# A change to a kernel

A Trainium2 kernel in raw Bass. Each change is traced through the code before it is run; then its result is given, and at the end why.

## The inputs

From the reference program:

~~~python
kernel_name = 'mk_lm_tower_d1_tok_ids1024_r4_8f4f24'
~~~

The reference program's inputs, by name, type and shape:

~~~text
x: int32 [16, 512]
L0_tok_emb: float32 [8000, 256]
L0_attn_key: float32 [512, 2, 256]
L0_attn_value: float32 [512, 2, 256]
L0_attn_mag_q: float32 []
L0_attn_dir_q: float32 [256, 256]
L0_attn_A_q: float32 [8, 256]
L0_attn_B_q: float32 [256, 8]
L0_attn_bias_q: float32 [256]
L0_attn_mag_v: float32 []
L0_attn_dir_v: float32 [256, 256]
L0_attn_A_v: float32 [8, 256]
L0_attn_B_v: float32 [256, 8]
L0_attn_bias_v: float32 [256]
L0_attn_k_w: float32 [256, 256]
L0_attn_k_b: float32 [256]
L0_attn_out_w: float32 [256, 256]
L0_attn_out_b: float32 [256]
L0_ffn_gw1: float32 [64, 256]
L0_ffn_gb1: float32 [64]
L0_ffn_gw2: float32 [8, 64]
L0_ffn_gb2: float32 [8]
L0_ffn_qWm: float32 [256, 256]
L0_ffn_qU: float32 [8, 256, 16]
L0_ffn_qS: float32 [8, 16]
L0_ffn_qV: float32 [8, 16, 256]
L0_ffn_qb: float32 [256]
L0_ffn_kWm: float32 [256, 256]
L0_ffn_kU: float32 [8, 256, 16]
L0_ffn_kS: float32 [8, 16]
L0_ffn_kV: float32 [8, 16, 256]
L0_ffn_kb: float32 [256]
L0_ffn_vWm: float32 [256, 256]
L0_ffn_vU: float32 [8, 256, 16]
L0_ffn_vS: float32 [8, 16]
L0_ffn_vV: float32 [8, 16, 256]
L0_ffn_vb: float32 [256]
L0_ffn_oWm: float32 [256, 256]
L0_ffn_oU: float32 [8, 256, 16]
L0_ffn_oS: float32 [8, 16]
L0_ffn_oV: float32 [8, 16, 256]
L0_ffn_ob: float32 [256]
~~~

## The kernel

This version passes the check below. Parts that the changes do not touch are left out, as marked.

~~~python
from contextlib import ExitStack
import numpy as np
import concourse.bass as bass
from concourse import mybir
F32, BF16, I32, U32 = mybir.dt.float32, mybir.dt.bfloat16, mybir.dt.int32, mybir.dt.uint32
ALU, ACT, AX = mybir.AluOpType, mybir.ActivationFunctionType, mybir.AxisListType
P = 128
BATCH, SEQ, D = 16, 512, 256
HEADS, HD = 16, 16
EXPERTS, RANK, GATE_H = 8, 16, 64
DORA_R = 8
TOK = 512
NT = TOK // P
ITEMS = BATCH * SEQ // TOK
KC = D // P
GROUPS, GH = 4, 4
SPLIT = 96
MASK0, MAX0, KALL = 96, 104, 106
SCALE = HD ** -0.5
EPS = 1e-5
FAR = 2.0 ** 40
PARTS = dict(q=(0, 0, 0, 1, 1, 2), k=(2, 0, 1, 0, 1, 0))
ROOT_STEPS = 12
NPROB = 8
def have(m):
    return 0 <= m < ITEMS
def weave(a, b):
    keyed = [((i + 0.5) / len(x), j, i, tok) for j, x in enumerate((a, b)) for i, tok in enumerate(x)]
    return [tok for _, _, _, tok in sorted(keyed, key=lambda e: e[:3])]
class Phase:
    def __init__(self, second):
        self.second = second
        self.blocks = 16 if second else 4
        self.steps = self.blocks // 4
        self.bank_of = dict(x="T", m="T", q0="A", k0="B", ct1="A", o0="B", o1="A", wo="B", q1="A", k1="B",
                            ct0="B", v0="A", v1="B", t0="A", t1="B", wq="A", wk="B", wv="A", pl="B")
        self.chain = dict(ms=1, x=1) if second else dict(ms=1, x=1, pns=2, lns=2, nm=1)
        self.use, self.chained = {}, {}
        count = {"T": 0, "A": 0, "B": 0}
        links = 0
        for n in range(-1, ITEMS + 1):
            for tok in self.tokens(n):
                kind, m, x = tok
                if kind in self.bank_of:
                    count[self.bank_of[kind]] += 1
                    self.use[kind, m, x] = count[self.bank_of[kind]]
                if kind == "M" and x[1] == self.blocks - 1:
                    self.chained["ms", m, x[0]] = links
                    links += self.chain["ms"]
                elif kind in self.chain:
                    self.chained[kind, m, x] = links
                    links += self.chain[kind]
    def roots(self, n):
        return [] if self.second else [("nm", n, i) for i in range(ROOT_STEPS)]
    def first_work(self, n, g):
        items, late, roots = [], [], self.roots(n)
        if g == 0:
            if have(n + 1) and n >= 1:
                items.append(("sw", n + 1, 0))
            items.append(("vc", n, 3))
            if n >= 1:
                items += [("ct1", n - 1, 0), ("o0", n - 1, 0), ("o1", n - 1, 0), ("lns", n - 1, 0)]
                late.append(("st", n - 1, 0))
            if have(n + 2):
                late.append(("pa", n + 2, 0))
        if g == 1:
            if have(n + 1):
                items += [("q1", n + 1, 0), ("k1", n + 1, 0), ("qm", n + 1, 1), ("km", n + 1, 1)]
            items = weave(items, ([("pns", n + 2, 0)] if have(n + 2) else []) + roots[:3])
        if g == 2:
            if have(n + 1):
                items += [("sw", n + 1, 1), ("v0", n + 1, 0), ("v1", n + 1, 0)]
            items = weave(items, roots[3:]) + ([("pna", n + 2, 0)] if have(n + 2) else [])
            late += [("rs", n, 0)] + ([("ps", n + 2, 0)] if have(n + 2) else [])
            if have(n + 3):
                late.append(("prep", n + 3, 0))
            late.append(("rb", n, 0))
        if g == 3:
            items.append(("ct0", n, 0))
            if n >= 1:
                items.append(("lna", n - 1, 0))
            if have(n + 2):
                items += [("t0", n + 2, 0), ("t1", n + 2, 0)]
            if n >= 1:
                items.append(("pl", n - 1, 0))
                late.append(("s2", n - 1, 0))
            if have(n + 2):
                items += [(x, n + 2, 0) for x in ("q0", "k0", "qm", "km")]
            if have(n + 1):
                late += [("vc", n + 1, i) for i in range(3)]
            if have(n + 3):
                late.append(("pg", n + 3, 0))
        return items, late
    def second_work(self, n, g):
        items, late = [], []
        if g == 0:
            items.append(("vc", n, 3))
            if have(n + 1):
                items += [(x, n + 1, 0) for x in ("q0", "k0", "qm", "km")]
                late.append(("sw", n + 1, 0))
            if have(n + 2):
                items.insert(0, ("prep", n + 2, 0))
        if g == 1:
            if n >= 1:
                items += [("ct1", n - 1, 0), ("o0", n - 1, 0), ("o1", n - 1, 0)]
                late.append(("st", n - 1, 0))
            items.append(("wo", n, 0))
        if g == 2:
            items.append(("rs", n, 0))
            if have(n + 1):
                items += [("q1", n + 1, 0), ("k1", n + 1, 0), ("qm", n + 1, 1), ("km", n + 1, 1)]
                late.append(("sw", n + 1, 1))
            late.append(("rb", n, 0))
        if g == 3:
            items.append(("ct0", n, 0))
            if have(n + 1):
                items += [("v0", n + 1, 0), ("v1", n + 1, 0)]
                late += [("vc", n + 1, i) for i in range(3)]
            if have(n + 2):
                items += [(x, n + 2, 0) for x in ("t0", "t1", "wq", "wk", "wv")]
        return items, late
    def tokens(self, n):
        if n == -1:
            prepare = lambda m: ([(x, m, 0) for x in ("prep", "pg", "pa", "ps", "pns")] + self.roots(m - 2)
                                 + [(x, m, 0) for x in ("pna", "t0", "t1")]
                                 + [(x, m, 0) for x in ("wq", "wk", "wv") if self.second])
            half = lambda m, c: [(f"q{c}", m, 0), (f"k{c}", m, 0), ("qm", m, c), ("km", m, c), ("sw", m, c)]
            out = prepare(0) + half(0, 0) + half(0, 1) + [("sr", 0, 0), ("sr", 0, 1), ("v0", 0, 0), ("v1", 0, 0)]
            out += [("vc", 0, 0), ("vc", 0, 1), ("vc", 0, 2), ("sr", 0, 2)] + prepare(1)
            if not self.second:
                out += half(1, 0) + [("prep", 2, 0), ("pg", 2, 0)]
            out += [("M", 0, (g, k)) for g in range(2) for k in range(self.blocks)]
            return out + [("m", 0, 0), ("md", 0, 0)]
        if n == ITEMS:
            out = [("pv", n - 1, (3, self.steps - 1)), ("x", n - 1, 3), ("ct1", n - 1, 0), ("o0", n - 1, 0), ("o1", n - 1, 0)]
            if not self.second:
                out += [("lns", n - 1, 0)] + self.roots(n) + [("lna", n - 1, 0), ("pl", n - 1, 0)]
            return out + [("st", n - 1, 0), ("s2", n - 1, 0)]
        out = []
        for g in range(GROUPS):
            ahead = lambda d: (n + (g + d) // 4, (g + d) % 4)
            before = (n, g - 1) if g else (n - 1, 3)
            started = [tok for tok in [("sr", *ahead(3)), ("md", *ahead(1))] if have(tok[1])]
            more, late = self.second_work(n, g) if self.second else self.first_work(n, g)
            turned = [("x", *before)] if have(before[0]) else []
            items = started + more[:1] + turned + more[1:]
            done = 0
            for k in range(self.blocks):
                out.append(("s", n, (g, k)))
                if k % 4 == 1:
                    step = g * self.steps + k // 4 - 1
                    if step >= 0:
                        out.append(("pv", n, (step // self.steps, step % self.steps)))
                    elif n > 0:
                        out.append(("pv", n - 1, (3, self.steps - 1)))
                if have(ahead(2)[0]):
                    out.append(("M", ahead(2)[0], (ahead(2)[1], k)))
                if k == 0 and have(ahead(1)[0]):
                    out.append(("m", *ahead(1)))
                if k >= 1:
                    upto = (k * len(items)) // (self.blocks - 1)
                    out += items[done:upto]
                    done = upto
            out += late
        return out
    def run(self, engine, handlers):
        def emit(template, reg):
            for kind, m, x in self.tokens(template):
                if kind not in handlers:
                    continue
                if reg is None:
                    value = lambda f, m=m: f(m)
                    item = m
                else:
                    def value(f, m=m):
                        a, b = f(m), f(m + 1)
                        assert a > 0 and f(m + ITEMS - 6) == a + (b - a) * (ITEMS - 6), kind
                        return reg * (b - a) + (a - 2 * (b - a)) if b != a else a
                    item = reg + (m - 2) if m != 2 else reg
                if isinstance(x, tuple):
                    handlers[kind](item, value, *x)
                else:
                    handlers[kind](item, value, x)
# ... lines 184 to 190 left out
def tower(nc, ctx, io, out):
    sb = lambda name, shape, dt: ctx.enter_context(nc.sbuf_tensor(name, shape, dt))
    ps = lambda name: ctx.enter_context(nc.psum_tensor(name, [P, 512], F32))
    sem = lambda name: ctx.enter_context(nc.semaphore(name))
    dram = lambda name, shape, dt: nc.dram_tensor(name, shape, dt, kind="Internal").ap()
# ... lines 196 to 216 left out
    W = {a: sb(f"w_{a}", [P, KC, D], F32) for a in "qkvo"}
# ... lines 218 to 245 left out
    def rsqrt_steps(eng, dst, var, tmp, y):
        magic = tmp.bitcast(I32)
        steps = [lambda: eng.tensor_scalar(magic, var.bitcast(I32), 1, None, ALU.logical_shift_right),
                 lambda: eng.tensor_scalar(y.bitcast(I32), magic, -1.0, float(0x5F3759DF), ALU.mult, ALU.add)]
        for i in range(3):
            to = dst if i == 2 else y
            steps += [lambda: eng.tensor_tensor(tmp, y, y, ALU.mult),
                      lambda: eng.scalar_tensor_tensor(out=tmp, in0=tmp, scalar=-0.5, in1=var, op0=ALU.mult, op1=ALU.mult),
                      lambda to=to: eng.scalar_tensor_tensor(out=to, in0=tmp, scalar=1.5, in1=y, op0=ALU.add, op1=ALU.mult)]
        return steps
    s_late = sem("su_late_loads")
    def setup():
# ... lines 258 to 268 left out
        with nc.Block() as block:
            @block.sync
            def _(sp):
                half = lambda w: w.rearrange("(c p) o -> p c o", p=P)
                loads = [(ident[:], io["c_ident"]), (mask_f[:], io["c_mask"])]
                for i, a in enumerate("qv"):
                    loads += [(A_t[a][:], io[f"a_A_{a}"]), (Bt_t[a][:], io[f"a_B_{a}T"]), (W[a][:], half(io[f"a_dir_{a}T"]))]
                    loads.append((mag[:, i:i + 1], io[f"a_mag_{a}"].to_broadcast([P, 1])))
                loads += [(W["k"][:], half(io["a_k_wT"])), (W["o"][:], half(io["a_out_wT"])), (mean_sel[:], io["c_mean"])]
                later = []
                for f, to in (("a", loads), ("f", later)):
                    for a in "qk":
                        to.append((bias_col[f, a][:], io[f"{f}_b{a}"].rearrange("(c p) -> p c", p=P)))
                    for a in "vo":
                        to.append((bias_row[f, a][:], io[f"{f}_b{a}"].rearrange("(a c) -> a c", a=1).to_broadcast([P, D])))
                for i, a in enumerate("qkvo"):
                    later += [(main[a][:], half(io[f"f_{a}WmT"])), (vall[a][:], io[f"f_{a}V"]), (uall[a][:], io[f"f_{a}UT"])]
                    later.append((sall[:, i:i + 1], io[f"f_{a}S"]))
                with nc.allow_non_contiguous_dma(reason="a few hundred bytes of biases"):
                    for to, of in loads:
# ... lines 289 to 301 left out
            def _(pool):
                nc.gpsimd.memset(kstack[MASK0:P], 1.0).then_inc(s_fill, 1)
# ... lines 304 to 306 left out
                def link(ins):
                    links[0] += 1
                    ins.then_inc(s_chain, 1)
                    dve.wait_ge(s_chain, links[0])
# ... lines 311 to 337 left out
            def _(pe):
                pe.wait_ge(s_w, setup.loads)
                for i, a in enumerate("qv"):
                    for c in range(KC):
                        last = nc.tensor.matmul(sc[i][:, c * D:(c + 1) * D], A_t[a][:, c * P:(c + 1) * P], Bt_t[a][:],
                                                start=True, stop=True)
                last.then_inc(s_pe, 1)
                pe.wait_ge(s_set, 2)
                nc.tensor.matmul(mx[0][:, 0:2], ones[:], ssum[:], start=True, stop=True).then_inc(s_pe, 1)
    def attention(second):
        ph = Phase(second)
        NB = ph.blocks
        pre = "f_" if second else "a_"
        fam = "f" if second else "a"
        s = {x: sem(pre + x) for x in (
            "score_ready", "exp_done", "max_ready", "max_done", "max_split", "pv_done", "ctx_copied",
            "qk_high", "qk_rest", "qk_parts", "v_copied", "chain", "xn_ready", "res_ready", "hout_ready",
            "hnew_ready", "uc_ready", "coef_ready", "waits_done", "pe_added")}
        free = {b: sem(f"{pre}bank{b}_free") for b in bank}
# ... lines 357 to 363 left out
        use = lambda kind, x=0: (lambda m: ph.use[kind, m, x])
        uc_order = [(kind[1], m) for n in range(-1, ITEMS + 1) for kind, m, _ in ph.tokens(n) if kind in ("wq", "wk", "wv", "wo")]
        uc_count = lambda m, a: uc_order.index((a, m)) + 1
        def hold(eng, semaphore, count):
            eng.wait_ge(semaphore, count)
            if not isinstance(count, int):
                eng.sem_inc(s["waits_done"])
        def before_use(eng, value, kind, x=0):
            first = value(lambda m: ph.use[kind, m, x] - 1)
            if not (isinstance(first, int) and first == 0):
                eng.wait_ge(free[ph.bank_of[kind]], value(lambda m: ph.use[kind, m, x] - 1))
        def wait_bank(eng, value, kind, x=0):
            eng.wait_ge(ready[ph.bank_of[kind]], value(use(kind, x)))
        with nc.Block() as block:
            @block.tensor
            def _(pe):
                mm = nc.tensor.matmul
                def read_out(value, kind, *operands):
                    for x in operands:
                        if ph.bank_of[x] != ph.bank_of[kind]:
                            pe.wait_ge(free[ph.bank_of[x]], value(use(x)))
                def score(m, value, g, k):
# ... lines 386 to 389 left out
                    block_no = lambda m: slot(m, g) * NB + k
                    if value(block_no) not in (0, 1) if isinstance(m, int) else True:
                        pe.wait_ge(s["exp_done"], value(lambda m: block_no(m) - 1))
                    to = sc[k % 2]
                    if second:
                        last = mm(to[:], kstack[0:KALL, g, j, t * P:(t + 1) * P], qstack[0:KALL, g, j, :], start=True, stop=True)
                    else:
                        for i in range(NT):
                            cols = slice(i * P, (i + 1) * P)
                            last = mm(to[:, cols], kstack[0:KALL, g, j, cols], qstack[0:KALL, g, j, cols], start=True, stop=True)
                    last.then_inc(s["score_ready"], 1)
                def maximum(m, value, g, k):
                    t, j = divmod(k, 4)
                    if k == 0:
                        pe.wait_ge(d_read[g], value(lambda m: 32 * (m + 1)))
                    block_no = lambda m: slot(m, g) * NB + k
                    if not isinstance(m, int) or block_no(m) > 1:
                        pe.wait_ge(s["max_done"], value(lambda m: block_no(m) - 1))
                    to = mx[k % 2]
                    if second:
                        last = mm(to[:], qstack[0:MAX0, g, j, t * P:(t + 1) * P], kstack[0:MAX0, g, j, :], start=True, stop=True)
                    else:
                        for i in range(NT):
                            cols = slice(i * P, (i + 1) * P)
                            last = mm(to[:, cols], qstack[0:MAX0, g, j, cols], kstack[0:MAX0, g, j, cols], start=True, stop=True)
                    last.then_inc(s["max_ready"], 1)
                def values(m, value, g, step):
                    first = lambda m: (slot(m, g) * ph.steps + step) * 4
                    pe.wait_ge(s["exp_done"], value(lambda m: first(m) + 4))
                    if step == 0:
                        pe.wait_ge(s["v_copied"], value(lambda m: slot(m, g) + 1))
                        if not isinstance(m, int) or slot(m, g) > 0:
                            pe.wait_ge(s["ctx_copied"], value(lambda m: slot(m, g)))
                    at = (g * ph.steps + step) * 4 % NPROB
                    for i in range(1 if second else NT):
                        for j in range(GH):
# ... lines 426 to 429 left out
                            else:
                                last = mm(ctxp[32 * j:32 * j + 32, cols], vp[:, i, h, :], prob[:, at + j, cols],
                                          start=True, stop=True)
                    last.then_inc(s["pv_done"], 1)
                def max_rows(m, value, g):
                    before_use(pe, value, "m", g)
                    pe.wait_ge(s["max_split"], value(lambda m: slot(m, g) + 1))
                    rows = bank["T"][0:2 * GH, :].bitcast(BF16)
                    for i in range(NT):
                        last = nc.tensor.transpose(rows[:, i * P:(i + 1) * P], mh[:, i, :, :].rearrange("p a j -> p (a j)"), identb[:])
                    last.then_inc(ready["T"], 1)
                def turn_context(m, value, g):
                    before_use(pe, value, "x", g)
                    pe.wait_ge(s["ctx_copied"], value(lambda m: slot(m, g) + 1))
                    for i in range(NT):
                        last = nc.tensor.transpose(bank["T"][:, i * P:(i + 1) * P], ctxS[:, i * P:(i + 1) * P], ident[:])
                    last.then_inc(ready["T"], 1)
                def turn_normal(c):
                    def f(m, value, _):
                        before_use(pe, value, f"ct{c}")
                        pe.wait_ge(free["T"], value(use("x", 2 * c + 1)))
                        to = bank[ph.bank_of[f"ct{c}"]]
                        for i in range(NT):
                            last = nc.tensor.transpose(to[:, i * P:(i + 1) * P], ctxn[:, i, c * P:(c + 1) * P], ident[:])
                        last.then_inc(ready[ph.bank_of[f"ct{c}"]], 1)
                    return f
                def turn_tokens(c):
                    def f(m, value, _):
                        before_use(pe, value, f"t{c}")
                        if second:
                            pe.wait_ge(d_x, value(lambda m: 16 * (m + 1)))
                        else:
                            pe.wait_ge(s["xn_ready"], value(lambda m: m + 1))
                        to = bank[ph.bank_of[f"t{c}"]]
                        for i in range(NT):
                            last = nc.tensor.transpose(to[:, i * P:(i + 1) * P], xn[:, i, c * P:(c + 1) * P], ident[:])
                        last.then_inc(ready[ph.bank_of[f"t{c}"]], 1)
                    return f
                def project_t(a, c):
                    def f(m, value, _):
                        before_use(pe, value, f"{a}{c}")
                        if c == 0:
                            read_out(value, f"{a}{c}", "t0", "t1", *(["w" + a] if second else []))
                        to = bank[ph.bank_of[f"{a}{c}"]]
                        for kc in range(KC):
                            last = mm(to[:], W[a][:, kc, c * P:(c + 1) * P], hnT[:, kc, :], start=(kc == 0), stop=(kc == KC - 1))
                        last.then_inc(ready[ph.bank_of[f"{a}{c}"]], 1)
                    return f
                def project(kind, a, half, src):
                    def f(m, value, _):
                        before_use(pe, value, kind)
                        if kind == "v0" and second:
                            read_out(value, kind, "wv")
                        if kind == "o0":
                            read_out(value, kind, "ct0", "ct1", *(["wo"] if second else []))
                        to = bank[ph.bank_of[kind]]
                        for i in (2 * half, 2 * half + 1):
                            for kc in range(KC):
                                last = mm(to[:, (i % 2) * D:(i % 2 + 1) * D], src[:, kc, i * P:(i + 1) * P], W[a][:, kc, :],
                                          start=(kc == 0), stop=(kc == KC - 1))
                        last.then_inc(ready[ph.bank_of[kind]], 1)
                    return f
                def experts(a):
                    def f(m, value, _):
                        before_use(pe, value, "w" + a)
                        pe.wait_ge(s["uc_ready"], value(lambda m: uc_count(m, a)))
                        to = bank[ph.bank_of["w" + a]]
                        for c in range(KC):
                            last = mm(to[:, c * D:(c + 1) * D], vall[a][:, c * P:(c + 1) * P], uc[a][:], start=True, stop=True)
                        last.then_inc(ready[ph.bank_of["w" + a]], 1)
                    return f
                def pool_tokens(m, value, _):
                    before_use(pe, value, "pl")
                    pe.wait_ge(s["hnew_ready"], value(lambda m: m + 1))
                    to = bank[ph.bank_of["pl"]]
                    for c in range(KC):
                        for i in range(NT):
                            last = mm(to[:, c * BATCH:(c + 1) * BATCH], hnew[:, i, c * P:(c + 1) * P], mean_sel[:],
                                      start=(i == 0), stop=(i == NT - 1))
                    last.then_inc(ready[ph.bank_of["pl"]], 1)
                ph.run(pe, dict(s=score, M=maximum, pv=values, m=max_rows, x=turn_context, ct0=turn_normal(0), ct1=turn_normal(1),
                                t0=turn_tokens(0), t1=turn_tokens(1), q0=project_t("q", 0), k0=project_t("k", 0),
                                q1=project_t("q", 1), k1=project_t("k", 1), v0=project("v0", "v", 0, hnT), v1=project("v1", "v", 1, hnT),
                                o0=project("o0", "o", 0, ctxT), o1=project("o1", "o", 1, ctxT), wq=experts("q"), wk=experts("k"),
                                wv=experts("v"), wo=experts("o"), pl=pool_tokens))
            @block.scalar
            def _(act):
                def exponent(m, value, g, k):
                    block_no = lambda m: slot(m, g) * NB + k
                    at = (g * NB + k) % NPROB
                    act.wait_ge(s["score_ready"], value(lambda m: block_no(m) + 1))
                    if k % 4 == 0 and (not isinstance(m, int) or block_no(m) >= NPROB):
                        act.wait_ge(s["pv_done"], value(lambda m: block_no(m) // 4 - 1))
                    nc.scalar.activation(prob[:, at, :], sc[k % 2][:], ACT.Exp, scale=SCALE).then_inc(s["exp_done"], 1)
                def copy_context(m, value, g, step):
                    if step != ph.steps - 1:
                        return
                    act.wait_ge(s["pv_done"], value(lambda m: (slot(m, g) + 1) * ph.steps))
                    if not isinstance(m, int) or slot(m, g) > 0:
                        act.wait_ge(ready["T"], value(lambda m: ph.use["x", m, g - 1] if g else ph.use["x", m - 1, 3]))
                    nc.scalar.copy(ctxS[:], ctxp[:]).then_inc(s["ctx_copied"], 1)
                def high_part(a, c):
                    def f(m, value, _):
                        wait_bank(act, value, f"{a}{c}")
                        if not isinstance(m, int) or m > 0:
                            act.wait_ge(d_write[c], value(lambda m: 96 * m))
                        nc.scalar.activation(part[a, c, 0][:], bank[ph.bank_of[f"{a}{c}"]][:], ACT.Identity,
                                             bias=bias_col[fam, a][:, c:c + 1]).then_inc(s["qk_high"], 1)
                    return f
                def max_rows(m, value, g):
                    hold(act, free["T"], value(use("m", g)))
                    for a in range(2):
                        act.dma_start(qstack[MAX0 + a:MAX0 + a + 1, g], mrow[a * GH:(a + 1) * GH, :]).then_inc(d_max[g], 16)
                def middle_part(a):
                    def f(m, value, c):
                        act.wait_ge(free[ph.bank_of[f"{a}{c}"]], value(use(f"{a}{c}")))
                        nc.scalar.copy(part[a, c, 1][:], rest[a][:]).then_inc(s["qk_rest"], 1)
                    return f
                def copy_bank(kind, to):
                    def f(m, value, _):
                        wait_bank(act, value, kind)
                        if kind == "ct0" and (not isinstance(m, int) or m > 0):
                            act.wait_ge(ready[ph.bank_of["o1"]], value(lambda m: ph.use["o1", m - 1, 0]))
                        nc.scalar.copy(to, bank[ph.bank_of[kind]][:]).then_inc(free[ph.bank_of[kind]], 1)
                    return f
                ph.run(act, dict(s=exponent, md=max_rows, pv=copy_context, q0=high_part("q", 0), k0=high_part("k", 0), q1=high_part("q", 1),
                                 k1=high_part("k", 1), qm=middle_part("q"), km=middle_part("k"), t0=copy_bank("t0", hnT[:, 0, :]), t1=copy_bank("t1", hnT[:, 1, :]),
                                 ct0=copy_bank("ct0", ctxT[:, 0, :]), ct1=copy_bank("ct1", ctxT[:, 1, :])))
            piece = {"q0": 1, "k0": 2, "q1": 3, "k1": 4}
            @block.vector
            def _(dve):
                def linker(value, key):
                    done = [0]
                    def link(ins):
                        done[0] += 1
                        ins.then_inc(s["chain"], 1)
                        k = done[0]
                        hold(dve, s["chain"], value(lambda m: ph.chained[key[0], m, key[1]] + k))
                    return link, done
                def maximum(m, value, g, k):
                    t, j = divmod(k, 4)
                    block_no = lambda m: slot(m, g) * NB + k
                    if k == 0 and (not isinstance(m, int) or slot(m, g) > 0):
                        dve.wait_ge(s["max_split"], value(lambda m: slot(m, g)))
                    dve.wait_ge(s["max_ready"], value(lambda m: block_no(m) + 1))
                    if second:
                        ins = nc.vector.tensor_reduce(mf[:, t, j:j + 1], mx[k % 2][:], AX.X, ALU.max, negate=True)
                    else:
                        ins = nc.vector.tensor_reduce(mf[:, :, j], mx[k % 2][:].rearrange("p (i q) -> p i q", i=NT), AX.X, ALU.max, negate=True)
                    ins.then_inc(s["max_done"], 1)
                    if k == NB - 1:
                        link, done = linker(value, ("ms", g))
                        dve.wait_ge(s["max_done"], value(lambda m: block_no(m) + 1))
                        if not isinstance(m, int) or slot(m, g) > 0:
                            dve.wait_ge(ready["T"], value(lambda m: ph.use["m", m, g - 1] if g else ph.use["m", m - 1, 3]))
                        link(nc.vector.tensor_copy(mh[:, :, 0, :], mf[:]))
                        nc.vector.tensor_tensor(mh[:, :, 1, :], mf[:], mh[:, :, 0, :], ALU.subtract).then_inc(s["max_split"], 1)
                        assert done[0] == ph.chain["ms"]
                def max_rows(m, value, g):
                    wait_bank(dve, value, "m", g)
                    if not isinstance(m, int) or slot(m, g) > 0:
                        dve.wait_ge(d_max[(g - 1) % 4], value(lambda m: 32 * (m + 1 if g else m)))
                    nc.vector.tensor_copy(mrow[:], bank["T"][0:2 * GH, :].bitcast(BF16)[:, 0:TOK]).then_inc(free["T"], 1)
                def normalise(m, value, g):
                    link, done = linker(value, ("x", g))
                    wait_bank(dve, value, "x", g)
                    heads = bank["T"][:].rearrange("p (i j e) -> p i j e", i=NT, j=GH)
                    link(nc.vector.reciprocal(rden[:], heads[:, :, :, HD]))
                    if not isinstance(m, int) or m > 0:
                        dve.wait_ge(ready[ph.bank_of[f"ct{g // 2}"]], value(lambda m: ph.use[f"ct{g // 2}", m - 1, 0]))
                    to = ctxn[:, :, g * 64:(g + 1) * 64].rearrange("p i (j e) -> p i j e", j=GH)
                    for i in range(NT):
                        last = nc.vector.tensor_tensor(to[:, i], heads[:, i, :, 0:HD],
                                                       rden[:, i, :].unsqueeze(2).to_broadcast([P, GH, HD]), ALU.mult)
                    last.then_inc(free["T"], 1)
                def rest_part(a, c):
                    kind = f"{a}{c}"
                    def f(m, value, _):
                        dve.wait_ge(s["qk_high"], value(lambda m: 4 * m + piece[kind]))
                        if not isinstance(m, int) or c or m > 0:
                            dve.wait_ge(s["qk_parts"], value(lambda m: 4 * m + piece[kind] - 2))
                        nc.vector.scalar_tensor_tensor(out=rest[a][:], in0=bank[ph.bank_of[kind]][:], scalar=bias_col[fam, a][:, c:c + 1],
                                                       in1=part[a, c, 0][:], op0=ALU.add, op1=ALU.subtract).then_inc(free[ph.bank_of[kind]], 1)
                    return f
                def take_values(kind, half):
                    def f(m, value, _):
                        wait_bank(dve, value, kind)
                        if half == 0 and (not isinstance(m, int) or m > 0):
                            dve.wait_ge(s["v_copied"], value(lambda m: 4 * m))
                        nc.vector.tensor_tensor(vs[:, 2 * half:2 * half + 2, :], bank[ph.bank_of[kind]][:].rearrange("p (i o) -> p i o", i=2),
                                                bias_row[fam, "v"][:].unsqueeze(1).to_broadcast([P, 2, D]), ALU.add).then_inc(free[ph.bank_of[kind]], 1)
                    return f
                def add_residual(kind, half):
                    def f(m, value, _):
                        wait_bank(dve, value, kind)
                        if half == 0:
                            dve.wait_ge(s["res_ready"], value(lambda m: m + 1))
                            if not isinstance(m, int) or m > 0:
                                dve.wait_ge(d_out, value(lambda m: 16 * m))
                        nc.vector.tensor_tensor(hout[:, 2 * half:2 * half + 2, :], bank[ph.bank_of[kind]][:].rearrange("p (i o) -> p i o", i=2),
                                                res[:, 2 * half:2 * half + 2, :], ALU.add).then_inc(free[ph.bank_of[kind]], 1)
                    return f
                def experts(a):
                    kind = "w" + a
                    def f(m, value, _):
                        wait_bank(dve, value, kind)
                        nc.vector.tensor_tensor(W[a][:], bank[ph.bank_of[kind]][:].rearrange("p (c o) -> p c o", c=KC),
                                                main[a][:], ALU.add).then_inc(free[ph.bank_of[kind]], 1)
                    return f
                def statistics(kind, src, at):
                    def f(m, value, _):
                        link, done = linker(value, (kind + "s", 0))
                        if kind == "pn":
                            dve.wait_ge(s["pe_added"], value(lambda m: m + 1))
                        else:
                            dve.wait_ge(free[ph.bank_of["o1"]], value(use("o1")))
                            dve.wait_ge(free[ph.bank_of["o0"]], value(use("o0")))
                        for i in range(NT):
                            ins = nc.vector.bn_stats(stats[kind][:, i, :], src[:, i, :])
                        link(ins)
                        for i in range(NT):
                            ins = nc.vector.bn_aggr(aggr[:, at + i, :], stats[kind][:, i, :])
                        ins.then_inc(s["chain"], 1)
                    return f
                def inverse_root(n, value, i):
                    dve.wait_ge(s["chain"], value(lambda n: ph.chained["nm", n, i - 1] + 1 if i else ph.chained["nm", n, 0]))
                    var = root[:, 3, :]
                    steps = [lambda: nc.vector.tensor_scalar(var, aggr[:, :, 1], EPS, None, ALU.add)]
                    steps += rsqrt_steps(nc.vector, root[:, 0, :], var, root[:, 1, :], root[:, 2, :])
                    assert len(steps) == ROOT_STEPS
                    steps[i]().then_inc(s["chain"], 1)
                def normalise_rows(kind, src, dst, at, done_sem):
                    def f(m, value, _):
                        back = 2 if kind == "pn" else -1
                        dve.wait_ge(s["chain"], value(lambda m: ph.chained["nm", m - back, ROOT_STEPS - 1] + 1))
                        if kind == "pn":
                            if not isinstance(m, int) or m > 0:
                                dve.wait_ge(ready[ph.bank_of["t1"]], value(lambda m: ph.use["t1", m - 1, 0]))
                        elif not isinstance(m, int) or m > 0:
                            dve.wait_ge(d_out2, value(lambda m: 16 * m))
                            dve.wait_ge(ready[ph.bank_of["pl"]], value(lambda m: ph.use["pl", m - 1, 0]))
                        for i in range(NT):
                            ins = nc.vector.tensor_scalar(dst[:, i, :], src[:, i, :], aggr[:, at + i, 0:1], root[:, 0, at + i:at + i + 1],
                                                          ALU.subtract, ALU.mult)
                        ins.then_inc(done_sem, 1)
                    return f
                def pool_tokens(m, value, _):
                    wait_bank(dve, value, "pl")
                    nc.vector.tensor_tensor(pooled[:].rearrange("p c b -> p (c b)"), bank[ph.bank_of["pl"]][:, 0:KC * BATCH],
                                            pooled[:].rearrange("p c b -> p (c b)"), ALU.add).then_inc(free[ph.bank_of["pl"]], 1)
                h = dict(M=maximum, m=max_rows, x=normalise, q0=rest_part("q", 0), k0=rest_part("k", 0), q1=rest_part("q", 1),
                         k1=rest_part("k", 1), v0=take_values("v0", 0), v1=take_values("v1", 1), o0=add_residual("o0", 0),
                         o1=add_residual("o1", 1), wq=experts("q"), wk=experts("k"), wv=experts("v"), wo=experts("o"), pl=pool_tokens)
                if not second:
                    h |= dict(pns=statistics("pn", emb_t, 0), pna=normalise_rows("pn", emb_t, xn, 0, s["xn_ready"]),
                              lns=statistics("ln", hout, NT), lna=normalise_rows("ln", hout, hnew, NT, s["hnew_ready"]),
                              nm=inverse_root)
                ph.run(dve, h)
            @block.gpsimd
            def _(pool):
                def low_part(a):
                    def f(m, value, c):
                        hold(pool, s["qk_rest"], value(lambda m: 4 * m + piece[f"{a}{c}"]))
                        nc.gpsimd.tensor_tensor(part[a, c, 2][:], rest[a][:], part[a, c, 1][:], ALU.subtract).then_inc(s["qk_parts"], 1)
                    return f
                def copy_values(m, value, g):
                    hold(pool, free[ph.bank_of["v1"]], value(use("v1")))
                    if not isinstance(m, int) or m > 0:
                        hold(pool, s["pv_done"], value(lambda m: (slot(m - 1, g) + 1) * ph.steps))
                    for i in range(NT):
                        ins = nc.gpsimd.tensor_copy(vp[:, i, g * GH:(g + 1) * GH, 0:HD],
                                                    vs[:, i, g * 64:(g + 1) * 64].rearrange("p (j e) -> p j e", j=GH))
                    ins.then_inc(s["v_copied"], 1)
                def residual_bias(m, value, _):
                    hold(pool, d_res, value(lambda m: 16 * (m + 1)))
                    nc.gpsimd.tensor_tensor(res[:], res[:], bias_row[fam, "o"][:].unsqueeze(1).to_broadcast([P, NT, D]), ALU.add).then_inc(s["res_ready"], 1)
                def scale_factor(a):
                    def f(m, value, _):
                        if value(lambda m: uc_count(m, a)) != 1 if isinstance(m, int) else True:
                            if not isinstance(m, int) or m > 0:
                                hold(pool, ready[ph.bank_of["w" + a]], value(lambda m: ph.use["w" + a, m - 1, 0]))
                        i = "qkvo".index(a)
                        nc.gpsimd.tensor_copy(coef_b[a][:], coef[:, bass.ds(m, 1), i:i + 1].rearrange("p b x -> p (b x)")).then_inc(s["coef_ready"], 1)
                        hold(pool, s["coef_ready"], value(lambda m: uc_count(m, a)))
                        nc.gpsimd.tensor_scalar(uc[a][:], uall[a][:], coef_b[a][:, 0:1], None, ALU.mult).then_inc(s["uc_ready"], 1)
                    return f
                def embed(m, value, _):
                    hold(pool, d_idx, value(lambda m: 16 * (m + 1)))
                    if not isinstance(m, int) or m > 0:
                        hold(pool, s["xn_ready"], value(lambda m: m))
                        hold(pool, d_h0, value(lambda m: 16 * m))
                    for i in range(NT):
                        pool.indirect_dma_start(out=emb_t[:, i, :], out_offset=None, in_=io["emb"],
                                                in_offset=bass.IndirectOffsetOnAxis(ap=idx_t[:, i:i + 1], axis=0)).then_inc(d_x, 16)
                def add_positions(m, value, _):
                    hold(pool, d_x, value(lambda m: 64 * (m + 1)))
                    hold(pool, d_pe, value(lambda m: 16 * (m + 1)))
                    nc.gpsimd.tensor_tensor(emb_t[:], emb_t[:], pe_t[:], ALU.add).then_inc(s["pe_added"], 1)
                h = dict(qm=low_part("q"), km=low_part("k"), vc=copy_values,
                         rb=residual_bias)
                if second:
                    h |= {"w" + a: scale_factor(a) for a in "qkvo"}
                else:
                    h |= dict(pg=embed, pa=add_positions)
                ph.run(pool, h)
            @block.sync
            def _(sp):
                def write_stack(m, value, c):
                    hold(sp, s["qk_parts"], value(lambda m: 4 * m + 2 * c + 2))
                    if not isinstance(m, int) or m > 0:
                        for g in (2 * c, 2 * c + 1):
                            hold(sp, d_read[g], value(lambda m: 32 * m))
                    for a in "qk":
                        for i in range(3):
                            first, times = PARTS[a].index(i), PARTS[a].count(i)
                            step = PARTS[a].index(i, first + 1) - first if times > 1 else 1
                            rows = stack_dram[a][c, :, first:first + (times - 1) * step + 1:step, :]
                            sp.dma_start(rows, part[a, c, i][:].unsqueeze(1).to_broadcast([P, times, TOK])).then_inc(d_write[c], 16)
                def read_stack(m, value, g):
                    c, heads = g // 2, slice(4 * (g % 2), 4 * (g % 2) + 4)
                    hold(sp, d_write[c], value(lambda m: 96 * (m + 1)))
                    if not isinstance(m, int) or m > 0:
                        hold(sp, s["score_ready"], value(lambda m: (slot(m - 1, g) + 1) * NB))
                    for a, stack in (("k", kstack), ("q", qstack)):
                        rows = stack_dram[a][c].rearrange("(h e) r t -> (e r) h t", h=8)
                        sp.dma_start(stack[0:SPLIT, g], rows[:, heads, :]).then_inc(d_read[g], 16)
                def load_residual(m, value, _):
                    if not isinstance(m, int) or m > 0:
                        hold(sp, free[ph.bank_of["o1"]], value(lambda m: ph.use["o1", m - 1, 0]))
                    if second:
                        src = by_batch(h1_dram)
                    else:
                        src = h0_dram
                        hold(sp, d_h0, value(lambda m: 16 * (m + 1)))
                    sp.dma_start(res[:], src[m]).then_inc(d_res, 16)
                def prepare(m, value, _):
                    if second:
                        if not isinstance(m, int) or m > 0:
                            hold(sp, ready[ph.bank_of["t1"]], value(lambda m: ph.use["t1", m - 1, 0]))
                        sp.dma_start(xn[:], by_batch(xn_dram)[m]).then_inc(d_x, 16)
                        return
                    if not isinstance(m, int) or m > 0:
                        hold(sp, d_x, value(lambda m: 64 * m))
                        hold(sp, s["pe_added"], value(lambda m: m))
                    sp.dma_start(idx_t[:], io["tokens"][m]).then_inc(d_idx, 16)
                    sp.dma_start(pe_t[:], io["c_pe"][m]).then_inc(d_pe, 16)
                def store_embedded(m, value, _):
                    hold(sp, s["pe_added"], value(lambda m: m + 1))
                    sp.dma_start(h0_dram[m], emb_t[:]).then_inc(d_h0, 16)
                def store(m, value, _):
                    hold(sp, free[ph.bank_of["o1"]], value(use("o1")))
                    hold(sp, free[ph.bank_of["o0"]], value(use("o0")))
                    if second:
                        sp.dma_start(out[m].rearrange("(i p) c -> p i c", p=P), hout[:]).then_inc(d_out, 16)
                    else:
                        sp.dma_start(by_item(h1_dram)[m], hout[:]).then_inc(d_out, 16)
                def store_normalised(m, value, _):
                        hold(sp, s["hnew_ready"], value(lambda m: m + 1))
                        sp.dma_start(by_item(xn_dram)[m], hnew[:]).then_inc(d_out2, 16)
                h = dict(sw=write_stack, sr=read_stack, rs=load_residual, prep=prepare, st=store)
                if not second:
                    h |= dict(ps=store_embedded, s2=store_normalised)
                ph.run(sp, h)
                hold(sp, d_out, 16 * ITEMS)
                if not second:
                    hold(sp, d_out2, 16 * ITEMS)
    def gating():
# ... lines 797 to 811 left out
        with nc.Block() as block:
            @block.sync
            def _(sp):
                loads = [(gw1[:], io["g_w1T"].rearrange("(c p) g -> p c g", p=P)), (gb1[:], io["g_b1"]), (gw2[:], io["g_w2T"]),
                         (gb2[:], io["g_b2"].to_broadcast([BATCH, EXPERTS])), (number[:], io["c_number"]), (spread[:], io["c_spread"])]
                for to, of in loads:
                    sp.dma_start(to, of).then_inc(s_l, 16)
                sp.wait_ge(s_late, setup.later)
                gating.loads = 16 * len(loads)
            @block.tensor
            def _(pe):
                pe.wait_ge(s_l, gating.loads)
                for c in range(KC):
                    last = nc.tensor.matmul(sc[0][0:GATE_H, 0:BATCH], gw1[:, c, :], pooled[:, c, :], start=(c == 0), stop=(c == KC - 1))
                last.then_inc(s_p, 1)
                pe.wait_ge(s_v, 1)
                nc.tensor.matmul(sc[1][0:BATCH, 0:EXPERTS], hid[:], gw2[:], start=True, stop=True).then_inc(s_p, 1)
                pe.wait_ge(s_v, 12)
                nc.tensor.transpose(mx[0][0:EXPERTS, 0:BATCH], gate[:, 0, :], ident[0:BATCH, 0:BATCH]).then_inc(s_p, 1)
                pe.wait_ge(s_v, 13)
                nc.tensor.matmul(mx[1][:, 0:BATCH], spread[:], gateT[:], start=True, stop=True).then_inc(s_p, 1)
            @block.scalar
            def _(act):
                act.wait_ge(s_v, 4)
                nc.scalar.activation(e2[:, 1:2], e2[:, 0:1], ACT.Exp).then_inc(s_a, 1)
            @block.vector
            def _(dve):
                v = nc.vector
                links = [0]
                def link(ins):
                    links[0] += 1
                    ins.then_inc(s_v, 1)
                    dve.wait_ge(s_v, links[0])
# ... lines 845 to 847 left out
                dve.wait_ge(s_p, 1)
                link(v.tensor_scalar(hid[:], sc[0][0:GATE_H, 0:BATCH], gb1[:, 0:1], 0.0, ALU.add, ALU.max))
                dve.wait_ge(s_p, 2)
                link(v.tensor_tensor(logit[:], sc[1][0:BATCH, 0:EXPERTS], gb2[:], ALU.add))
                link(v.max(top[:], logit[:]))
                link(v.tensor_tensor(e2[:, 0:1], top[:, 1:2], top[:, 0:1], ALU.subtract))
                link(v.max_index(topi[:], top[:], logit[:]))
# ... lines 855 to 867 left out
    setup()
    attention(False)
    gating()
    attention(True)
def positions():
    pos = np.arange(SEQ, dtype=np.float32)[:, None]
    i = np.arange(D)
    denom = np.power(np.float32(10000.0), (2 * (i // 2)).astype(np.float32) / np.float32(D), dtype=np.float32)
    angle = (pos / denom).astype(np.float32)
    return np.where(i % 2 == 0, np.sin(angle), np.cos(angle)).astype(np.float32)
def kernel(**inputs):
# ... lines 879 to 903 left out
    lay["c_mean"] = np.tile(np.eye(BATCH, dtype=np.float32) / SEQ, (P // BATCH, 1))
    lay["c_pe"] = np.repeat(positions(), BATCH, axis=0).reshape(ITEMS, NT, P, D).transpose(0, 2, 1, 3)
    lay["c_number"] = np.tile(np.arange(EXPERTS, dtype=np.float32), (BATCH, 1))
    lay["c_spread"] = np.repeat(np.eye(EXPERTS, dtype=np.float32), RANK, axis=1)
    nc = _bacc.Bacc("TRN2", target_bir_lowering=False, num_devices=1)
    arrays, io = {}, {}
    for name, v in lay.items():
        v = np.ascontiguousarray(v)
        arrays[f"in_{name}"] = v
        io[name] = nc.dram_tensor(f"in_{name}", v.shape, mybir.dt.from_np(v.dtype), kind="ExternalInput").ap()
    out = nc.dram_tensor("out_0", (BATCH, SEQ, D), F32, kind="ExternalOutput").ap()
# ... lines 915 to 919 left out
~~~

## The check

Each version is built for the chip and then run in the instruction-level simulator with its race detector on. The run must end, and the outputs must be finite and agree with the reference within bounds. A version can fail by a data race, a semaphore race, a deadlock, NaN or inf, wrong values, a read of memory that it has not written, or a refusal by the build. The simulator fills memory that was never written with NaN and refuses most reads of bytes that still belong to an earlier tile.

## Change 1, to the kernel above

~~~diff
--- before.py
+++ after.py
@@ -47,7 +47,8 @@
                 if kind == "M" and x[1] == self.blocks - 1:
                     self.chained["ms", m, x[0]] = links
                     links += self.chain["ms"]
-                elif kind in self.chain:
+                elif kind == "ux" or kind in self.chain and kind != "x":
+                    kind = kind.lstrip("u")
                     self.chained[kind, m, x] = links
                     links += self.chain[kind]
     def roots(self, n):
@@ -120,6 +121,21 @@
                 items += [(x, n + 2, 0) for x in ("t0", "t1", "wq", "wk", "wv")]
         return items, late
     def tokens(self, n):
+        out, pending = [], []
+        for tok in self.work(n):
+            kind = tok[0]
+            due = [p for p in pending if kind == "lns" or p[1] and kind not in ("pv", "M")
+                   or self.bank_of.get(kind) == self.bank_of[p[0][0]]]
+            upto = max([pending.index(p) + 1 for p in due], default=0)
+            out += [("u" + k, m, x) for (k, m, x), _ in pending[:upto]]
+            pending = pending[upto:]
+            if kind == "s":
+                pending = [(p, True) for p, _ in pending]
+            out.append(tok)
+            if kind in self.bank_of and kind not in ("t0", "t1", "ct0", "ct1"):
+                pending.append((tok, False))
+        return out + [("u" + k, m, x) for (k, m, x), _ in pending]
+    def work(self, n):
         if n == -1:
             prepare = lambda m: ([(x, m, 0) for x in ("prep", "pg", "pa", "ps", "pns")] + self.roots(m - 2)
                                  + [(x, m, 0) for x in ("pna", "t0", "t1")]
@@ -677,9 +693,10 @@
                     wait_bank(dve, value, "pl")
                     nc.vector.tensor_tensor(pooled[:].rearrange("p c b -> p (c b)"), bank[ph.bank_of["pl"]][:, 0:KC * BATCH],
                                             pooled[:].rearrange("p c b -> p (c b)"), ALU.add).then_inc(free[ph.bank_of["pl"]], 1)
-                h = dict(M=maximum, m=max_rows, x=normalise, q0=rest_part("q", 0), k0=rest_part("k", 0), q1=rest_part("q", 1),
-                         k1=rest_part("k", 1), v0=take_values("v0", 0), v1=take_values("v1", 1), o0=add_residual("o0", 0),
-                         o1=add_residual("o1", 1), wq=experts("q"), wk=experts("k"), wv=experts("v"), wo=experts("o"), pl=pool_tokens)
+                h = dict(M=maximum, um=max_rows, ux=normalise, uq0=rest_part("q", 0), uk0=rest_part("k", 0), uq1=rest_part("q", 1),
+                         uk1=rest_part("k", 1), uv0=take_values("v0", 0), uv1=take_values("v1", 1), uo0=add_residual("o0", 0),
+                         uo1=add_residual("o1", 1), uwq=experts("q"), uwk=experts("k"), uwv=experts("v"), uwo=experts("o"),
+                         upl=pool_tokens)
                 if not second:
                     h |= dict(pns=statistics("pn", emb_t, 0), pna=normalise_rows("pn", emb_t, xn, 0, s["xn_ready"]),
                               lns=statistics("ln", hout, NT), lna=normalise_rows("ln", hout, hnew, NT, s["hnew_ready"]),
~~~

### Trace

1. Hunks in order.
 - `Phase.__init__`: the chain-link count for normalise moves from token `x` to token `ux`. It touches `self.chained["x", ...]` and the counts waited for on `s["chain"]`.
 - `tokens`: now a wrapper over the old list, renamed `work`. For every kind in `bank_of` except t0, t1, ct0 and ct1 it emits a later token `"u"+kind`. Banks T, A and B are concerned.
 - Vector handler dict: keys m, x, q0, k0, q1, k1, v0, v1, o0, o1, w*, pl become `u...`. The Vector read of each of those banks, and its increment of `free[...]`, moves later in Vector order. PE, ScalarE, GpSimd and SP keep the old keys and order.

2. Names. `"ux".lstrip("u")` gives `"x"`, so `self.chained["x", m, g]` exists under the key that `linker(value, ("x", g))` reads. `elif kind == "ux" or kind in self.chain and kind != "x"` counts each x once, at its new Vector position. `"um"` and the others are not in `bank_of`, so `self.use` counts are unchanged. No KeyError arises.

3. When is a deferred token released? `due` holds p in three cases: kind is `"lns"`; p[1] is True and kind is neither pv nor M; or the new token has p's bank. p[1] becomes True only at `if kind == "s"`. The release comes just before the token that is due, and the rest at the end of the call.
 In a steady body (n = 2, blocks = 4): s0, M0, m, s1, pv, M1, then the first item. `m` is pending at s1, flagged there, held over pv and M1, and `um` is emitted before that item. Vector order is M0, M1, um. The delay is one reduction.

4. Does PE in the steady body wait for a bank that Vector frees only after an M which PE has not issued? `before_use` waits for the previous use of the same bank, and that use's `u` token is emitted before the new bank token. Everything Vector does before it belongs to earlier tokens. PE's M1 sits behind s1 and pv, whose waits are exp_done, v_copied and ctx_copied, and `copy_context` waits only `ready["T"]` of an older x. That closes for PE.

5. ScalarE `md` does `hold(act, free["T"], value(use("m", g)))`. With blocks = 4 `um` comes before the first item at k = 1; with blocks = 16 it comes at the latest before s2. Vector's M1 needs only PE's M1, which needs `max_done` for earlier blocks. No circle there.

6. Statistics on `lns` wait for `free` of o1 and o0, increments that Vector itself makes. The clause `kind == "lns"` flushes all pending first, so that self-wait closes.

7. Template n = -1 contains no `s` token at all, so p[1] stays False throughout. Releases there come only from a same-bank token or the end. The list for the first phase, in order: prepare(0), half(0,0), half(0,1), sr, sr, v0, v1, vc 0, vc 1, vc 2, sr, prepare(1), half(1,0), and so on.

8. half(0,0) and half(0,1): q0 (A) pending, k0 (B) pending, qm, km, sw; q1 (A) releases uq0, k1 (B) releases uk0. Could this part hang? ScalarE runs q0, k0, then qm, which waits `free[A]` for q0. Vector reaches uq0 after only prepare(0)'s work, and its wait is `qk_high` >= 1, already met by the high part. uk0 waits `qk_high` >= 2, also issued before qm. GpSimd qm and km then finish. v0 (A) releases uq1 and v1 (B) releases uk1. uq1 waits `qk_high` >= 3 and `qk_parts` >= 1, both reachable. No block up to here.

9. After `v0`, `v1`, the pending list is [v0, v1], both False. The next tokens are vc(0,0), vc(0,1), vc(0,2), sr(0,2). None has a bank and none is `lns`, so nothing is released. prepare(1) gives prep, pg, pa, ps, pns, twelve nm, pna, then t0 and t1. t0 is bank A and releases uv0; t1 is bank B and releases uv1. Vector's order is therefore: uk1, pns(1), nm x 12, pna(1), uv0, uv1.

10. What does pns(1) wait for? `dve.wait_ge(s["pe_added"], value(lambda m: m + 1))` with m = 1, so 2. The only increment of `pe_added` is in GpSimd `add_positions`, token pa; pa(0) gives 1 and pa(1) the second.

11. What stands before pa(1) on GpSimd? Its order in this template is pg 0, pa 0, qm, km, qm, km, vc(0,0), vc(0,1), vc(0,2), pg 1, pa 1. `copy_values` begins with `hold(pool, free[ph.bank_of["v1"]], value(use("v1")))`. Bank B uses so far: t1(0)=1, k0=2, k1=3, v1=4. So vc(0,0) waits `free[B]` >= 4.
 The increments of `free[B]`: ScalarE's t1 copy (1), uk0 (2), uk1 (3), uv1 (4). The fourth can come only from `take_values("v1", 1)`, now keyed `uv1`. The next later B user, t1(1), is held on PE by `before_use`, also for 4, and ScalarE's copy of it waits `ready[B]` = 5. Nobody else supplies the fourth.

12. The circle: GpSimd at vc(0,0) waits for uv1; Vector has uv1 behind pns(1); pns(1) waits for pa(1); pa(1) is behind vc(0,0) on GpSimd. Each engine's sequencer executes its waits in program order, so neither passes. Before the change `v1` was itself the Vector token and came before pns(1), which is why the passing version got through.

13. Is the printed order possibly altered by the omitted part of `run`? `emit` walks `self.tokens(template)` in order for each engine, and n = -1 must be a prologue since it alone holds pg 0 and half(0,0). The circle is within one template and independent of the loop registers.

14. The rest, briefly. In the second phase prepare(1) has no pns handler on Vector and no pg or pa on GpSimd, so this circle is confined to the first phase. Data hazards of the moved reads: PE's overwrite of a bank waits on `free`, which the moved reader still increments; `mh`, `rest` and `ctxn` keep their explicit waits. No race appears before the stop.

15. Weighing: one finding, certain on every schedule, in the prologue of attention(False), before any score block. Forecast: the run stops with Vector at pe_added >= 2 and GpSimd at free[B] >= 4, a deadlock. No earlier refusal or race is seen in the printed lines.

Verdict before the run: it deadlocks (chance of passing: 3 in 100).

### Result

The version deadlocked.

~~~text
DeadlockException: Deadlock detected!
simulate(): machine quiescent with 31 timeline(s) still parked — deadlock:
  core 0 I-232: parked on SemWait { wait: SyncWait { sync_type: semaphore, id: 129, ant_name: Some("a_bankA_free"), wait_mode: sem_ge_imm, wait_value: Some(4), wait_reg: None }, receive_overhead_ns: 12 }
  core 0 I-2525: parked on SemWait { wait: SyncWait { sync_type: semaphore, id: 132, ant_name: Some("a_bankA_ready"), wait_mode: sem_ge_imm, wait_value: Some(5), wait_reg: None }, receive_overhead_ns: 8 }
  core 0 I-3181: parked on SemWait { wait: SyncWait { sync_type: semaphore, id: 127, ant_name: Some("a_pe_added"), wait_mode: sem_ge_imm, wait_value: Some(2), wait_reg: None }, receive_overhead_ns: 7 }
[cut]
~~~

## Trying a fix

Step 12's circle: `a_pe_added` 2 parks Vector, `a_bankA_free` 4 PE's `t0`, `a_bankA_ready` 5 ScalarE; GpSimd is cut. Flush at `pns`. Same slip: first phase, PE's `ct1` waits for `ux`, which Vector holds behind M(3), later on PE. Flush there too; steady deferral stays.

~~~diff
--- before.py
+++ after.py
@@ -125,5 +125,5 @@
         for tok in self.work(n):
             kind = tok[0]
-            due = [p for p in pending if kind == "lns" or p[1] and kind not in ("pv", "M")
+            due = [p for p in pending if kind in ("lns", "pns", "ct1") or p[1] and kind not in ("pv", "M")
                    or self.bank_of.get(kind) == self.bank_of[p[0][0]]]
             upto = max([pending.index(p) + 1 for p in due], default=0)
~~~

`uv0` and `uv1` now precede pns(1), so `free[B]` reaches 4 and GpSimd can issue pa(1). `ux` now precedes M(3), so PE's `ct1` gets its count of `free["T"]`. Each extra flush only moves a read back towards its former place, and the chain counts come from the same list. The remaining risk is another cross-engine wait on a deferred read, or a race in a left-out part; both look less likely than a pass. Chance of passing: 86 in 100.

The patched version passed the check.

The run confirms that the two flushes together end the deadlock; neither was tested alone, and the patched version was not run on a chip. The patch cures the fault. It gives up the deferral of `uv0` and `uv1` past `pns(1)`, and of `ux` past M3 at g = 0 of the first phase. "Steady deferral stays" is too broad: at g = 1 of the first phase, where item n + 2 exists, `x` and then `pns` both fall in k = 2, so the flush at `pns` also gives up the deferral of that `ux` past M3, although pa(n + 2) already stands at g = 0 there. The deferrals of `um`, and of `ux` at g = 2 and g = 3, stay. "`a_pe_added` 2 parks Vector": the message names no engine, and SP's `store_embedded` for item 1 also waits for 2.

## Why change 1 failed

The deciding rule comes from the code: each engine's waits stand in its own program order, so a deferred read must not end up behind a wait that itself needs the read's increment. Before the change, `v1` and `x` were themselves Vector's tokens, ahead of `pns(1)` and M3. A chip would hang too; the Trainium skill's page "Debugging Trainium Hangs" names unsatisfiable semaphore waits as a cause.

The trace in hindsight. The forecast was right, by the real cause. Steps 9 to 12 decided it: the release points of `uv0` and `uv1`, the count of `free["B"]` to 4, and the circle through `pe_added` >= 2. Bank A's fourth use is likewise `v0`, which fits the `a_bankA_free` wait that the trace did not list.

Step 4 is false where it says that the steady body closes for PE: it looks at `before_use` and the waits before M1, and misses `pe.wait_ge(free["T"], value(use("x", 2 * c + 1)))` in `turn_normal`. At g = 0 of the first phase, with n >= 1, `x` and then `ct1` both fall in k = 2, and `ux` came only after M3. Step 15's "one finding" is therefore one too few, though the failing run stopped before reaching the second.

Step 4's "waits only" is also too narrow: `copy_context` waits for `pv_done` too, which PE's own earlier `pv` raises, so this adds no circle. Its wait list for `s1` rests partly on left-out lines of `score`. Step 13 rests on left-out lines of `run`; the parked `pe_added` wait at 2 supports it. The failing run supports step 14's absence of races only up to its stop; beyond that, the pass of the patched version supports it for that near schedule.

To carry over. When a change delays one engine's bank reads until a later token releases them, walk the prologue template too, look at every wait for the read's increment and not only those of the next user of the bank, and check that nothing now ahead of the delayed read on that engine waits for another engine that itself waits for the read's increment.
